# A change to a kernel

A Trainium2 kernel in Tile. Each change is traced through the code before it is run; then its result is given, and at the end why.

## The reference

~~~python
import numpy as np
import jax
import jax.numpy as jnp
def _softmax(x, axis=-1):
    return jax.nn.softmax(x, axis=axis)
def _gelu(x):
    return jax.nn.gelu(x, approximate=True)
def _silu(x):
    return jax.nn.silu(x)
def _sigmoid(x):
    return jax.nn.sigmoid(x)
def _layernorm(x, axis=-1, eps=1e-05):
    m = jnp.mean(x, axis=axis, keepdims=True)
    v = jnp.var(x, axis=axis, keepdims=True)
    return (x - m) / jnp.sqrt(v + eps)
def _scatter_add(tgt, idx, src, axis=0):
    return tgt.at[idx].add(src)
def _segment_sum(src, seg, n):
    return jax.ops.segment_sum(src, seg, n)
kernel_name = 'mk_seq_preln_d1_jaxref_r4_f75eec'
def setup_inputs(seed: int=0):
    np.random.seed(seed)
    _w = jnp.asarray
    def _L0_attn_setup():
        import jax, jax.numpy as jnp
        import numpy as np
        D_IN = 256
        D_OUT = 256
        key = jax.random.key(seed)
        kx, kq, kk, kv = jax.random.split(key, 4)
        x = jax.random.normal(kx, (4, 512, D_IN), dtype=jnp.float32)
        s = 1.0 / np.sqrt(D_IN)
        Wq = jax.random.uniform(kq, (D_IN, D_OUT), jnp.float32, -s, s)
        Wk = jax.random.uniform(kk, (D_IN, D_OUT), jnp.float32, -s, s)
        Wv = jax.random.uniform(kv, (D_IN, D_OUT), jnp.float32, -s, s)
        return {'x': x, 'Wq': Wq, 'Wk': Wk, 'Wv': Wv}
    _L0_attn_in = _L0_attn_setup()
    def _L0_ffn_setup():
        import jax, jax.numpy as jnp
        import numpy as np
        B, S, H = (2, 512, 256)
        E_ROUTED = 8
        TOP_K = 2
        I = 512
        key = jax.random.key(seed)
        ks = jax.random.split(key, 9)
        s = 0.02
        return {'x': jax.random.normal(ks[0], (B, S, H), dtype=jnp.float32), 'shared_gate': jax.random.normal(ks[1], (I, H), dtype=jnp.float32) * s, 'shared_up': jax.random.normal(ks[2], (I, H), dtype=jnp.float32) * s, 'shared_down': jax.random.normal(ks[3], (H, I), dtype=jnp.float32) * s, 'gate_w': jax.random.normal(ks[4], (E_ROUTED, H, I), dtype=jnp.float32) * s, 'up_w': jax.random.normal(ks[5], (E_ROUTED, H, I), dtype=jnp.float32) * s, 'down_w': jax.random.normal(ks[6], (E_ROUTED, I, H), dtype=jnp.float32) * s, 'router_w': jax.random.normal(ks[7], (E_ROUTED, H), dtype=jnp.float32) * s, 'routing_bias': jnp.zeros((E_ROUTED,), dtype=jnp.float32)}
    _L0_ffn_in = _L0_ffn_setup()
    _d = {'L0_attn_x': _L0_attn_in['x'], 'L0_attn_Wq': _L0_attn_in['Wq'], 'L0_attn_Wk': _L0_attn_in['Wk'], 'L0_attn_Wv': _L0_attn_in['Wv'], 'L0_ffn_shared_gate': _L0_ffn_in['shared_gate'], 'L0_ffn_shared_up': _L0_ffn_in['shared_up'], 'L0_ffn_shared_down': _L0_ffn_in['shared_down'], 'L0_ffn_gate_w': _L0_ffn_in['gate_w'], 'L0_ffn_up_w': _L0_ffn_in['up_w'], 'L0_ffn_down_w': _L0_ffn_in['down_w'], 'L0_ffn_router_w': _L0_ffn_in['router_w'], 'L0_ffn_routing_bias': _L0_ffn_in['routing_bias']}
    _x0 = _d['L0_attn_x']
    _d['L0_attn_x'] = jax.random.normal(jax.random.fold_in(jax.random.key(seed), 1), (8, 512, 256), dtype=_x0.dtype)
    del _x0
    return _d
def reference(L0_attn_x, L0_attn_Wq, L0_attn_Wk, L0_attn_Wv, L0_ffn_shared_gate, L0_ffn_shared_up, L0_ffn_shared_down, L0_ffn_gate_w, L0_ffn_up_w, L0_ffn_down_w, L0_ffn_router_w, L0_ffn_routing_bias):
    def _L0_attn_ref(x, Wq, Wk, Wv):
        import jax, jax.numpy as jnp
        import numpy as np
        D_IN = 256
        D_OUT = 256
        n = x.shape[1]
        q = jnp.einsum('bnd,de->bne', x, Wq)
        k = jnp.einsum('bnd,de->bne', x, Wk)
        v = jnp.einsum('bnd,de->bne', x, Wv)
        scores = jnp.einsum('bqe,bke->bqk', q, k)
        causal = jnp.tril(jnp.ones((n, n), dtype=bool))
        scores = jnp.where(causal, scores, -jnp.inf)
        attn = jax.nn.softmax(scores / jnp.sqrt(jnp.float32(k.shape[-1])), axis=-1)
        return jnp.einsum('bqk,bke->bqe', attn, v)
    def _L0_ffn_ref(x, shared_gate, shared_up, shared_down, gate_w, up_w, down_w, router_w, routing_bias):
        import jax, jax.numpy as jnp
        import numpy as np
        B, S, H = (2, 512, 256)
        E_ROUTED = 8
        TOP_K = 2
        I = 512
        b, s, h = x.shape
        shared = jnp.einsum('bsi,hi->bsh', jax.nn.silu(jnp.einsum('bsh,ih->bsi', x, shared_gate)) * jnp.einsum('bsh,ih->bsi', x, shared_up), shared_down)
        logits = jnp.einsum('bsh,eh->bse', x, router_w) + routing_bias
        probs = jax.nn.sigmoid(logits)
        scores, indices = jax.lax.top_k(probs, TOP_K)
        scores = scores / jnp.sum(scores, axis=-1, keepdims=True)
        t = b * s
        xf = x.reshape(t, h)
        idx = indices.reshape(t, TOP_K)
        sc = scores.reshape(t, TOP_K)
        w = jnp.zeros((t, E_ROUTED), dtype=x.dtype)
        w = w.at[jnp.arange(t)[:, None], idx].add(sc)
        g = jax.nn.silu(jnp.einsum('th,ehi->tei', xf, gate_w))
        u = jnp.einsum('th,ehi->tei', xf, up_w)
        combined = jnp.einsum('tei,eih,te->th', g * u, down_w, w)
        return shared + combined.reshape(b, s, h)
    x = L0_attn_x
    x = x + _L0_attn_ref(_layernorm(x, axis=-1), L0_attn_Wq, L0_attn_Wk, L0_attn_Wv)
    x = x + _L0_ffn_ref(_layernorm(x, axis=-1), L0_ffn_shared_gate, L0_ffn_shared_up, L0_ffn_shared_down, L0_ffn_gate_w, L0_ffn_up_w, L0_ffn_down_w, L0_ffn_router_w, L0_ffn_routing_bias)
    return x
_drawn_inputs = setup_inputs
def setup_inputs(seed=0):
    import zlib
    import numpy as np
    out = dict(_drawn_inputs(seed))
    spreads = {'L0_ffn_routing_bias': (0.0, 0.8)}
    factors = {'L0_ffn_gate_w': 3.398,
     'L0_ffn_up_w': 3.355,
     'L0_ffn_down_w': 3.355,
     'L0_ffn_router_w': 3.923,
     'L0_ffn_shared_gate': 2.858,
     'L0_ffn_shared_up': 2.692,
     'L0_ffn_shared_down': 2.703}
    for name, (base, spread) in spreads.items():
        noise = np.random.default_rng([zlib.crc32(name.encode()), seed]).standard_normal(out[name].shape)
        drawn = base * np.exp(spread * noise) if base else spread * noise
        out[name] = jnp.asarray(drawn.astype(out[name].dtype))
    for name, factor in factors.items():
        out[name] = (out[name] * factor).astype(out[name].dtype)
    return out
~~~

## The kernel

This version passes the check below. Lines that stand in the diff are not repeated here, as marked.

~~~python
from contextlib import ExitStack
import concourse.bass as bass
# ... lines 3 to 18 stand in the diff
    tc: tile.TileContext,
    x: bass.AP,
    wq: bass.AP,
    wk: bass.AP,
    wv: bass.AP,
    sh_gate: bass.AP,
    sh_up: bass.AP,
    sh_down: bass.AP,
    gate_w: bass.AP,
    up_w: bass.AP,
    down_w: bass.AP,
    router: bass.AP,
    r_bias: bass.AP,
    out: bass.AP,
):
# ... lines 34 to 60 stand in the diff
        nc.scalar.dma_start(out=t, in_=w.rearrange("(c p) e -> p c e", p=P))
        w_qkv.append(t)
    wq_sb, wk_sb, wv_sb = w_qkv
    r_sb = const.tile([P, ND, E], F32, tag="router", name="r_sb")
    nc.scalar.dma_start(out=r_sb, in_=router.rearrange("(c p) e -> p c e", p=P))
# ... lines 66 to 281 stand in the diff
    import concourse.tile as _tile
    from concourse import mybir as _mybir
    from concourse.bass_utils import run_bass_kernel_spmd as _run
    given = {k: _np.asarray(v) for k, v in inputs.items()}
    laid = {
        "x": given["L0_attn_x"],
        "wq": given["L0_attn_Wq"],
        "wk": given["L0_attn_Wk"],
        "wv": given["L0_attn_Wv"],
        "sh_gate": given["L0_ffn_shared_gate"].T,
        "sh_up": given["L0_ffn_shared_up"].T,
        "sh_down": given["L0_ffn_shared_down"].T,
        "gate_w": given["L0_ffn_gate_w"],
        "up_w": given["L0_ffn_up_w"],
        "down_w": given["L0_ffn_down_w"],
        "router": given["L0_ffn_router_w"].T,
        "r_bias": given["L0_ffn_routing_bias"].reshape(1, -1),
    }
    nc = _bacc.Bacc("TRN2", target_bir_lowering=False, num_devices=1)
    arrays, args = {}, []
    for name, a in laid.items():
        a = _np.ascontiguousarray(a)
        arrays[f"in_{name}_dram"] = a
        args.append(nc.dram_tensor(f"in_{name}_dram", a.shape, _mybir.dt.from_np(a.dtype), kind="ExternalInput").ap())
    out = nc.dram_tensor("out_0_dram", given["L0_attn_x"].shape, F32, kind="ExternalOutput").ap()
    with _tile.TileContext(nc) as tc:
        kernel_body(tc, *args, out)
    r = _run(nc, [arrays], core_ids=[0])
    return r.results[0]["out_0_dram"]
~~~

## The check

Each version is built for the chip and then run in the instruction-level simulator with its race detector on. The run must end, and the outputs must be finite and agree with the reference within bounds. A version can fail by a data race, a semaphore race, a deadlock, NaN or inf, wrong values, a read of memory that it has not written, or a refusal by the build. The simulator fills memory that was never written with NaN and refuses most reads of bytes that still belong to an earlier tile. Tile gives a tile its slot at its first write; tiles of one tag take their slots in the order in which the code first writes them, while other ready work may be reordered; a deadlock over slots is found when the kernel is built.

## Change 1, to the kernel above

~~~diff
--- before.py
+++ after.py
@@ -3,16 +3,19 @@
 import concourse.tile as tile
 from concourse import mybir
 from concourse.bass import ds, ts
-from concourse.masks import make_causal_mask, make_identity
+from concourse.masks import make_causal_mask, make_identity, make_upper_triangular
 from concourse._compat import with_exitstack
 F32 = mybir.dt.float32
+I32 = mybir.dt.int32
 AF = mybir.ActivationFunctionType
 ALU = mybir.AluOpType
 AX = mybir.AxisListType
 PSUM = bass.MemoryType.PSUM
+DRAM = bass.MemoryType.DRAM
 P = 128
 EPS = 1e-5
 MASKED = -1e30
+IN_TABLE = "the table's entries are worked out below from counts of tokens, and lie within these bounds for any counts"
 @with_exitstack
 def kernel_body(
     ctx: ExitStack,
@@ -34,27 +37,32 @@
     nc = tc.nc
     B, S, D = x.shape
     E, _, I = gate_w.shape
+    TOP = 2
     NT = S // P
     ND = D // P
     NI = I // P
     NALL = B * NT
+    T = B * S
+    NS = (TOP * T + E * (P - 1)) // P
+    OWN = T + P
+    SPARE = NS - TOP * T // P
+    ROWS = E * OWN + SPARE * P
+    WE = 2 * ND * I + NI * D
+    EARLY = B // 2
     RS = 1.0 / D ** 0.5
     assert D == 256, "the scale of the scores is a power of two, so it goes into q exactly"
     const = ctx.enter_context(tc.tile_pool(name="const", bufs=1))
     keep = ctx.enter_context(tc.tile_pool(name="keep", bufs=1))
-    weights = ctx.enter_context(tc.tile_pool(name="weights", bufs=3))
-    work = ctx.enter_context(tc.tile_pool(name="work", bufs=2))
     small = ctx.enter_context(tc.tile_pool(name="small", bufs=4))
+    dram = ctx.enter_context(tc.tile_pool(name="dram", bufs=1, space=DRAM))
     ps_t = ctx.enter_context(tc.tile_pool(name="ps_t", bufs=2, space=PSUM))
     ps_m = ctx.enter_context(tc.tile_pool(name="ps_m", bufs=4, space=PSUM))
     ps_o = ctx.enter_context(tc.tile_pool(name="ps_o", bufs=2, space=PSUM))
-    xs = [keep.tile([P, NT, D], F32, tag=f"x{b}", name=f"x{b}") for b in range(B)]
-    hTs = [keep.tile([P, ND, S], F32, tag=f"hT{b}", name=f"hT{b}") for b in range(B)]
-    def load_x(b):
-        src = x[b].rearrange("(c p) d -> p c d", p=P)
-        for c in range(NT):
-            nc.sync.dma_start(out=xs[b][:, c, :], in_=src[:, c, :])
-    load_x(0)
+    rows_h = dram.tile([ROWS, D], F32, tag="rows_h", name="rows_h")
+    rows_y = dram.tile([NS * P, D], F32, tag="rows_y", name="rows_y")
+    x2_d = [dram.tile([P, NT, D], F32, tag=f"x2d{b}", name=f"x2d{b}") for b in range(B)]
+    sh_d = [dram.tile([P, NT, D], F32, tag=f"shd{b}", name=f"shd{b}") for b in range(EARLY)]
+    hT_d = {b: dram.tile([P, ND, S], F32, tag=f"hTd{b}", name=f"hTd{b}") for b in range(EARLY, B)}
     w_qkv = []
     for n, w in (("q", wq), ("k", wk), ("v", wv)):
         t = const.tile([P, ND, D], F32, tag=f"w{n}", name=f"w{n}")
@@ -66,216 +74,416 @@
     bias_sb = const.tile([P, NT, E], F32, tag="bias", name="bias_sb")
     for c in range(NT):
         nc.scalar.dma_start(out=bias_sb[:, c, :], in_=r_bias.to_broadcast([P, E]))
-    for b in range(1, B):
-        load_x(b)
     ident = const.tile([P, P], F32, tag="ident", name="ident")
     make_identity(nc, ident)
     causal = const.tile([P, P], F32, tag="causal", name="causal")
     make_causal_mask(nc, causal, MASKED)
     minus_half = const.tile([P, NT], F32, tag="mhalf", name="minus_half")
     nc.gpsimd.memset(minus_half, -0.5)
-    order = const.tile([P, NALL, E], F32, tag="order", name="order")
+    before = const.tile([P, P], F32, tag="before", name="before")
+    make_upper_triangular(nc, before, 1.0, diag=False)
+    ones = const.tile([P, P], F32, tag="ones", name="ones")
+    nc.gpsimd.memset(ones, 1.0)
+    order = const.tile([P, NT, E], F32, tag="order", name="order")
+    base = const.tile([P, NT, E], F32, tag="base", name="base")
     for e in range(E):
         nc.gpsimd.memset(order[:, :, e : e + 1], float(E - e))
-    logits = keep.tile([P, NALL, E], F32, tag="logits", name="logits")
-    w_ffn = {}
-    def load_ffn(e):
-        g, u, d = (sh_gate, sh_up, sh_down) if e == 0 else (gate_w[e - 1], up_w[e - 1], down_w[e - 1])
-        wg = weights.tile([P, ND, I], F32, tag="wg", name=f"wg{e}")
-        wu = weights.tile([P, ND, I], F32, tag="wu", name=f"wu{e}")
-        wd = weights.tile([P, NI, D], F32, tag="wd", name=f"wd{e}")
-        nc.sync.dma_start(out=wg, in_=g.rearrange("(c p) i -> p c i", p=P))
-        nc.sync.dma_start(out=wu, in_=u.rearrange("(c p) i -> p c i", p=P))
-        nc.sync.dma_start(out=wd, in_=d.rearrange("(c p) h -> p c h", p=P))
-        w_ffn[e] = (wg, wu, wd)
-    def stats_of(mv, b, c):
+        nc.gpsimd.memset(base[:, :, e : e + 1], float(e * OWN))
+    steps = const.tile([P, E, NALL], F32, tag="steps", name="steps")
+    nc.gpsimd.iota(steps, pattern=[[0, E], [P, NALL]], base=0, channel_multiplier=0,
+                   allow_small_or_imprecise_dtypes=True)
+    slot_no = const.tile([P, NS, E], F32, tag="slot_no", name="slot_no")
+    nc.gpsimd.iota(slot_no, pattern=[[1, NS], [0, E]], base=0, channel_multiplier=0,
+                   allow_small_or_imprecise_dtypes=True)
+    zeros = const.tile([P, D], F32, tag="zeros", name="zeros")
+    nc.gpsimd.memset(zeros, 0.0)
+    for s in range(SPARE):
+        nc.scalar.dma_start(out=rows_h[ds(E * OWN + s * P, P), :], in_=zeros)
+    w_all = keep.tile([P, E * WE], F32, tag="w_all", name="w_all")
+    w_sh = keep.tile([P, WE], F32, tag="w_sh", name="w_sh")
+    def load_expert(dst, g, u, d):
+        gu = ND * I
+        nc.sync.dma_start(out=dst[:, :gu].rearrange("p (c i) -> p c i", c=ND), in_=g.rearrange("(c p) i -> p c i", p=P))
+        nc.sync.dma_start(out=dst[:, gu : 2 * gu].rearrange("p (c i) -> p c i", c=ND), in_=u.rearrange("(c p) i -> p c i", p=P))
+        nc.sync.dma_start(out=dst[:, 2 * gu :].rearrange("p (c h) -> p c h", c=NI), in_=d.rearrange("(c p) h -> p c h", p=P))
+    run = keep.tile([P, NT + 1, E], F32, tag="run", name="run")
+    nc.gpsimd.memset(run, 0.0)
+    hots = [keep.tile([P, NALL, E], F32, tag=f"hot{r}", name=f"hot{r}") for r in range(TOP)]
+    tops = [keep.tile([P, NALL], F32, tag=f"top{r}", name=f"top{r}") for r in range(TOP)]
+    slots = [keep.tile([P, NALL], F32, tag=f"slot{r}", name=f"slot{r}") for r in range(TOP)]
+    def stats_of(mv, src, c):
         st = small.tile([P, 6], F32, tag="bnst", name="bnst")
-        nc.vector.bn_stats(out=st, in_=xs[b][:, c, :])
+        nc.vector.bn_stats(out=st, in_=src)
         nc.vector.bn_aggr(out=mv[:, c, :], in_=st)
-    def normalized_T(mv, b, dst):
+    def rstd_of(mv):
         var = small.tile([P, NT], F32, tag="var", name="var")
         nc.vector.tensor_scalar_add(var, mv[:, :, 1], EPS)
         rstd = small.tile([P, NT], F32, tag="rstd", name="rstd")
         nc.gpsimd.tensor_tensor(out=rstd, in0=var, in1=minus_half, op=ALU.pow)
-        xn = work.tile([P, NT, D], F32, tag="xn", name="xn")
-        for c in range(NT):
-            nc.vector.tensor_scalar(
-                out=xn[:, c, :], in0=xs[b][:, c, :],
-                scalar1=mv[:, c, 0:1], scalar2=rstd[:, c : c + 1],
-                op0=ALU.subtract, op1=ALU.mult,
-            )
-        for k in range(ND):
-            pt = ps_t.tile([P, S], F32, tag="t", name="pt")
-            for c in range(NT):
-                nc.tensor.transpose(pt[:, ts(c, P)], xn[:, c, ts(k, P)], ident)
-            nc.scalar.copy(dst[:, k, :], pt)
-    def project(b):
-        mv = small.tile([P, NT, 2], F32, tag="mv", name="mv")
-        for c in range(NT):
-            stats_of(mv, b, c)
-        xT = work.tile([P, ND, S], F32, tag="xT", name="xT")
-        normalized_T(mv, b, xT)
-        qT = work.tile([P, ND, S], F32, tag="qT", name="qT")
-        kT = work.tile([P, ND, S], F32, tag="kT", name="kT")
-        v = work.tile([P, NT, D], F32, tag="v", name="v")
-        for w, dst in ((wq_sb, qT), (wk_sb, kT)):
-            for m in range(ND):
-                pm = ps_m.tile([P, S], F32, tag="m", name="pm")
+        return rstd
+    with ExitStack() as first:
+        work = first.enter_context(tc.tile_pool(name="work", bufs=2))
+        def load_x(b):
+            t = work.tile([P, NT, D], F32, tag="x", name=f"x{b}", bufs=2)
+            src = x[b].rearrange("(c p) d -> p c d", p=P)
+            for c in range(NT):
+                nc.sync.dma_start(out=t[:, c, :], in_=src[:, c, :])
+            return t
+        def normalized_T(mv, xb, dst, tag, bufs):
+            rstd = rstd_of(mv)
+            rows = []
+            for c in range(NT):
+                xn = work.tile([P, D], F32, tag=tag, name=tag, bufs=bufs)
+                nc.vector.tensor_scalar(
+                    out=xn, in0=xb[:, c, :],
+                    scalar1=mv[:, c, 0:1], scalar2=rstd[:, c : c + 1],
+                    op0=ALU.subtract, op1=ALU.mult,
+                )
+                rows.append(xn)
+            for k in range(ND):
+                pt = ps_t.tile([P, S], F32, tag="t", name="pt")
+                for c in range(NT):
+                    nc.tensor.transpose(pt[:, ts(c, P)], rows[c][:, ts(k, P)], ident)
+                nc.scalar.copy(dst[:, k, :], pt)
+            return rows
+        def project(xb):
+            mv = small.tile([P, NT, 2], F32, tag="mv", name="mv")
+            for c in range(NT):
+                stats_of(mv, xb[:, c, :], c)
+            xT = work.tile([P, ND, S], F32, tag="xT", name="xT", bufs=1)
+            normalized_T(mv, xb, xT, "xn", 4)
+            qT = work.tile([P, ND, S], F32, tag="qT", name="qT")
+            kT = work.tile([P, ND, S], F32, tag="kT", name="kT")
+            v = work.tile([P, NT, D], F32, tag="v", name="v")
+            for w, dst in ((wq_sb, qT), (wk_sb, kT)):
+                for m in range(ND):
+                    pm = ps_m.tile([P, S], F32, tag="m", name="pm")
+                    for k in range(ND):
+                        nc.tensor.matmul(
+                            pm, lhsT=w[:, k, ts(m, P)], rhs=xT[:, k, :],
+                            start=(k == 0), stop=(k == ND - 1),
+                        )
+                    if dst is qT:
+                        nc.scalar.activation(dst[:, m, :], pm, AF.Copy, scale=RS)
+                    else:
+                        nc.vector.tensor_copy(dst[:, m, :], pm)
+            for c in range(NT):
+                pm = ps_m.tile([P, D], F32, tag="m", name="pm")
                 for k in range(ND):
                     nc.tensor.matmul(
-                        pm, lhsT=w[:, k, ts(m, P)], rhs=xT[:, k, :],
+                        pm, lhsT=xT[:, k, ts(c, P)], rhs=wv_sb[:, k, :],
                         start=(k == 0), stop=(k == ND - 1),
                     )
-                if dst is qT:
-                    nc.scalar.activation(dst[:, m, :], pm, AF.Copy, scale=RS)
-                else:
-                    nc.vector.tensor_copy(dst[:, m, :], pm)
-        for c in range(NT):
-            pm = ps_m.tile([P, D], F32, tag="m", name="pm")
+                nc.vector.tensor_copy(v[:, c, :], pm)
+            return qT, kT, v
+        def scores(i, qT, kT):
+            n = (i + 1) * P
+            sc = ps_m.tile([P, S], F32, tag="m", name="sc")
             for k in range(ND):
                 nc.tensor.matmul(
-                    pm, lhsT=xT[:, k, ts(c, P)], rhs=wv_sb[:, k, :],
+                    sc[:, :n], lhsT=qT[:, k, ts(i, P)], rhs=kT[:, k, :n],
                     start=(k == 0), stop=(k == ND - 1),
                 )
-            nc.vector.tensor_copy(v[:, c, :], pm)
-        return qT, kT, v
-    def scores(i, qT, kT):
-        n = (i + 1) * P
-        sc = ps_m.tile([P, S], F32, tag="m", name="sc")
+            nc.vector.tensor_tensor(out=sc[:, ts(i, P)], in0=sc[:, ts(i, P)], in1=causal, op=ALU.add)
+            top = small.tile([P, 1], F32, tag="top", name="top")
+            nc.vector.tensor_reduce(out=top, in_=sc[:, :n], axis=AX.X, op=ALU.max, negate=True)
+            ex = work.tile([P, S], F32, tag="ex", name="ex")
+            tot = small.tile([P, 1], F32, tag="tot", name="tot")
+            nc.scalar.activation(ex[:, :n], sc[:, :n], AF.Exp, bias=top, accum_out=tot)
+            inv = small.tile([P, 1], F32, tag="inv", name="inv")
+            nc.vector.reciprocal(inv, tot)
+            return ex, inv
+        def attend(xb, i, ex, inv, v, mv):
+            n = (i + 1) * P
+            pt = ps_t.tile([P, S], F32, tag="t", name="pt")
+            for j in range(i + 1):
+                nc.tensor.transpose(pt[:, ts(j, P)], ex[:, ts(j, P)], ident)
+            exT = work.tile([P, S], F32, tag="exT", name="exT")
+            nc.scalar.copy(exT[:, :n], pt[:, :n])
+            av = ps_o.tile([P, D], F32, tag="o", name="av")
+            for j in range(i + 1):
+                nc.tensor.matmul(
+                    av, lhsT=exT[:, ts(j, P)], rhs=v[:, j, :], start=(j == 0), stop=(j == i)
+                )
+            nc.vector.scalar_tensor_tensor(
+                out=xb[:, i, :], in0=av, scalar=inv, in1=xb[:, i, :], op0=ALU.mult, op1=ALU.add
+            )
+            stats_of(mv, xb[:, i, :], i)
+        def route(b, hT):
+            pl = ps_o.tile([P, NT, E], F32, tag="o", name="pl")
+            for c in range(NT):
+                for k in range(ND):
+                    nc.tensor.matmul(
+                        pl[:, c, :], lhsT=hT[:, k, ts(c, P)], rhs=r_sb[:, k, :],
+                        start=(k == 0), stop=(k == ND - 1),
+                    )
+            wide = [P, NT, E]
+            prob = small.tile(wide, F32, tag="prob", name="prob")
+            nc.vector.tensor_tensor(out=prob, in0=pl, in1=bias_sb, op=ALU.add)
+            nc.scalar.activation(prob, prob, AF.Exp, scale=-1.0)
+            nc.vector.tensor_scalar_add(prob, prob, 1.0)
+            nc.vector.reciprocal(prob, prob)
+            here = ts(b, NT)
+            for r in range(TOP):
+                top, hot = tops[r][:, here], hots[r][:, here, :]
+                nc.vector.tensor_reduce(out=top, in_=prob, axis=AX.X, op=ALU.max)
+                nc.vector.tensor_tensor(
+                    out=hot, in0=prob, in1=top.unsqueeze(2).to_broadcast(wide), op=ALU.is_equal
+                )
+                nc.vector.tensor_tensor(out=hot, in0=hot, in1=order, op=ALU.mult)
+                win = small.tile([P, NT], F32, tag="win", name="win")
+                nc.vector.tensor_reduce(out=win, in_=hot, axis=AX.X, op=ALU.max)
+                nc.vector.tensor_tensor(
+                    out=hot, in0=order, in1=win.unsqueeze(2).to_broadcast(wide), op=ALU.is_equal
+                )
+                if r == 0:
+                    nc.vector.scalar_tensor_tensor(
+                        out=prob, in0=hot, scalar=-2.0, in1=prob, op0=ALU.mult, op1=ALU.add
+                    )
+            mask = small.tile(wide, F32, tag="mask", name="mask")
+            nc.vector.tensor_tensor(out=mask, in0=hots[0][:, here, :], in1=hots[1][:, here, :], op=ALU.add)
+            if b:
+                nc.vector.tensor_copy(run[:, 0, :], run[:, NT, :])
+            for c in range(NT):
+                nc.vector.tensor_tensor(out=run[:, c + 1, :], in0=run[:, c, :], in1=mask[:, c, :], op=ALU.add)
+            pp = ps_o.tile(wide, F32, tag="o", name="pp")
+            nc.tensor.matmul(pp, lhsT=before, rhs=mask, start=True, stop=False)
+            nc.tensor.matmul(pp, lhsT=ones, rhs=run[:, :NT, :], start=False, stop=True)
+            place = small.tile(wide, F32, tag="place", name="place")
+            nc.vector.tensor_tensor(out=place, in0=pp, in1=base, op=ALU.add)
+            at = small.tile([P, TOP, NT], I32, tag="at", name="at")
+            for r in range(TOP):
+                pick = small.tile(wide, F32, tag="pick", name="pick")
+                nc.vector.tensor_tensor(out=pick, in0=place, in1=hots[r][:, here, :], op=ALU.mult)
+                nc.vector.tensor_reduce(out=slots[r][:, here], in_=pick, axis=AX.X, op=ALU.add)
+                nc.vector.tensor_copy(at[:, r, :], slots[r][:, here])
+            return at
+        def dispatch(at, rows):
+            for c in range(NT):
+                for r in range(TOP):
+                    nc.gpsimd.indirect_dma_start(
+                        out=rows_h[:, :], out_offset=bass.IndirectOffsetOnAxis(ap=at[:, r, c : c + 1], axis=0),
+                        in_=rows[c], in_offset=None,
+                    )
+        def shared_beside(b, half, hT):
+            n = S // 2
+            at = ds(half * n, n)
+            gu = ND * I
+            hid = work.tile([P, NI, n], F32, tag="hid", name="hid", bufs=1)
+            for m in range(NI):
+                pg = ps_m.tile([P, 2, n], F32, tag="m", name="pg")
+                for w in range(2):
+                    for k in range(ND):
+                        nc.tensor.matmul(
+                            pg[:, w, :], lhsT=w_sh[:, ds(w * gu + k * I + m * P, P)], rhs=hT[:, k, at],
+                            start=(k == 0), stop=(k == ND - 1),
+                        )
+                sg = work.tile([P, n], F32, tag="sg", name="sg")
+                nc.scalar.activation(sg, pg[:, 0, :], AF.Tanh, scale=0.5)
+                nc.vector.scalar_tensor_tensor(
+                    out=sg, in0=sg, scalar=1.0, in1=pg[:, 0, :], op0=ALU.add, op1=ALU.mult
+                )
+                nc.vector.tensor_tensor(out=hid[:, m, :], in0=pg[:, 1, :], in1=sg, op=ALU.mult)
+            for j in range(n // P):
+                po = ps_o.tile([P, D], F32, tag="o", name="po")
+                for m in range(NI):
+                    nc.tensor.matmul(
+                        po, lhsT=hid[:, m, ts(j, P)], rhs=w_sh[:, ds(2 * gu + m * D, D)],
+                        start=(m == 0), stop=(m == NI - 1),
+                    )
+                sh = work.tile([P, D], F32, tag="sh", name="sh")
+                nc.scalar.activation(sh, po, AF.Copy, scale=0.5)
+                nc.sync.dma_start(out=sh_d[b][:, half * (n // P) + j, :], in_=sh)
+        xb = load_x(0)
+        made = project(xb)
+        load_expert(w_sh, sh_gate, sh_up, sh_down)
+        waiting = []
+        for b in range(B):
+            qT, kT, v = made
+            nxt = load_x(b + 1) if b + 1 < B else None
+            if b < E:
+                load_expert(w_all[:, ts(b, WE)], gate_w[b], up_w[b], down_w[b])
+            mv = small.tile([P, NT, 2], F32, tag="mv2", name="mv2")
+            sc = scores(0, qT, kT)
+            for i in range(NT):
+                ahead = scores(i + 1, qT, kT) if i + 1 < NT else None
+                if ahead is None and nxt is not None:
+                    made = project(nxt)
+                attend(xb, i, *sc, v, mv)
+                sc = ahead
+            nc.sync.dma_start(out=x2_d[b], in_=xb)
+            hT = work.tile([P, ND, S], F32, tag="hT", name="hT", bufs=3)
+            rows = normalized_T(mv, xb, hT, "hn", 8)
+            dispatch(route(b, hT), rows)
+            if b < EARLY:
+                waiting += [(b, 0, hT), (b, 1, hT)]
+            else:
+                nc.sync.dma_start(out=hT_d[b], in_=hT)
+            if waiting:
+                shared_beside(*waiting.pop(0))
+            xb = nxt
+        while waiting:
+            shared_beside(*waiting.pop(0))
+    plan = ctx.enter_context(tc.tile_pool(name="plan", bufs=1))
+    pc = ps_o.tile([P, E], F32, tag="o", name="pc")
+    nc.tensor.matmul(pc, lhsT=ones, rhs=run[:, NT, :], start=True, stop=True)
+    count = plan.tile([P, E], F32, tag="count", name="count")
+    nc.vector.tensor_copy(count, pc)
+    blank = plan.tile([P, E], I32, tag="blank", name="blank")
+    nc.vector.tensor_tensor(out=blank, in0=count, in1=base[:, 0, :], op=ALU.add)
+    for e in range(E):
+        row = nc.sync.value_load(blank[0:1, e : e + 1])
+        row = nc.s_assert_within(row, e * OWN, e * OWN + T, skip_runtime_bounds_check_because=IN_TABLE)
+        nc.sync.dma_start(out=rows_h[ds(row, P), :], in_=zeros)
+    more = plan.tile([P, E, NALL], F32, tag="more", name="more")
+    nc.vector.tensor_tensor(
+        out=more, in0=count.unsqueeze(2).to_broadcast([P, E, NALL]), in1=steps, op=ALU.is_gt
+    )
+    tiles = plan.tile([P, E], F32, tag="tiles", name="tiles")
+    nc.vector.tensor_reduce(out=tiles, in_=more, axis=AX.X, op=ALU.add)
+    ends = plan.tile([P, E], F32, tag="ends", name="ends")
+    nc.vector.tensor_tensor_scan(ends, ones[:, :E], tiles, 0.0, ALU.mult, ALU.add)
+    by_tile = [P, NS, E]
+    past = plan.tile(by_tile, F32, tag="past", name="past")
+    nc.vector.tensor_tensor(out=past, in0=ends.unsqueeze(1).to_broadcast(by_tile), in1=slot_no, op=ALU.is_le)
+    whose = plan.tile([P, NS], F32, tag="whose", name="whose")
+    nc.vector.tensor_reduce(out=whose, in_=past, axis=AX.X, op=ALU.add)
+    nc.vector.tensor_tensor(out=past, in0=past, in1=tiles.unsqueeze(1).to_broadcast(by_tile), op=ALU.mult)
+    start = plan.tile([P, NS], F32, tag="start", name="start")
+    nc.vector.tensor_reduce(out=start, in_=past, axis=AX.X, op=ALU.add)
+    nc.vector.tensor_tensor(out=start, in0=slot_no[:, :, 0], in1=start, op=ALU.subtract)
+    nc.vector.tensor_scalar(out=start, in0=start, scalar1=float(P), scalar2=None, op0=ALU.mult)
+    table = plan.tile([P, 2, NS], I32, tag="table", name="table")
+    nc.vector.scalar_tensor_tensor(
+        out=table[:, 0, :], in0=whose, scalar=float(OWN), in1=start, op0=ALU.mult, op1=ALU.add
+    )
+    nc.vector.tensor_scalar(
+        out=table[:, 1, :], in0=whose, scalar1=float(E - 1), scalar2=float(WE), op0=ALU.min, op1=ALU.mult
+    )
+    wide = [P, NALL, E]
+    shift = plan.tile([P, E], F32, tag="shift", name="shift")
+    nc.vector.tensor_tensor(out=shift, in0=ends, in1=tiles, op=ALU.subtract)
+    nc.vector.scalar_tensor_tensor(
+        out=shift, in0=shift, scalar=float(P), in1=base[:, 0, :], op0=ALU.mult, op1=ALU.subtract
+    )
+    both = plan.tile([P, NALL], F32, tag="both", name="both")
+    nc.vector.tensor_tensor(out=both, in0=tops[0], in1=tops[1], op=ALU.add)
+    nc.vector.reciprocal(both, both)
+    lies = []
+    for r in range(TOP):
+        moved = plan.tile(wide, F32, tag="moved", name="moved")
+        nc.vector.tensor_tensor(out=moved, in0=hots[r], in1=shift.unsqueeze(1).to_broadcast(wide), op=ALU.mult)
+        by = plan.tile([P, NALL], F32, tag="by", name="by")
+        nc.vector.tensor_reduce(out=by, in_=moved, axis=AX.X, op=ALU.add)
+        lie = plan.tile([P, NALL], I32, tag=f"lie{r}", name=f"lie{r}")
+        nc.vector.tensor_tensor(out=lie, in0=slots[r], in1=by, op=ALU.add)
+        nc.vector.tensor_tensor(out=tops[r], in0=tops[r], in1=both, op=ALU.mult)
+        lies.append(lie)
+    late = ctx.enter_context(tc.tile_pool(name="late", bufs=2))
+    gu = ND * I
+    def fetch(t):
+        row = nc.sync.value_load(table[0:1, 0, t : t + 1])
+        row = nc.s_assert_within(row, 0, ROWS - P, skip_runtime_bounds_check_because=IN_TABLE)
+        h = late.tile([P, D], F32, tag="h", name="h", bufs=4)
+        nc.sync.dma_start(out=h, in_=rows_h[ds(row, P), :])
+        return h
+    def expert_up(t, h):
+        w = nc.tensor.value_load(table[0:1, 1, t : t + 1])
+        w = nc.s_assert_within(w, 0, (E - 1) * WE, skip_runtime_bounds_check_because=IN_TABLE)
+        pt = ps_t.tile([P, D], F32, tag="t", name="pt")
         for k in range(ND):
-            nc.tensor.matmul(
-                sc[:, :n], lhsT=qT[:, k, ts(i, P)], rhs=kT[:, k, :n],
-                start=(k == 0), stop=(k == ND - 1),
-            )
-        nc.vector.tensor_tensor(out=sc[:, ts(i, P)], in0=sc[:, ts(i, P)], in1=causal, op=ALU.add)
-        top = small.tile([P, 1], F32, tag="top", name="top")
-        nc.vector.tensor_reduce(out=top, in_=sc[:, :n], axis=AX.X, op=ALU.max, negate=True)
-        ex = work.tile([P, S], F32, tag="ex", name="ex", bufs=3)
-        tot = small.tile([P, 1], F32, tag="tot", name="tot")
-        nc.scalar.activation(ex[:, :n], sc[:, :n], AF.Exp, bias=top, accum_out=tot)
-        inv = small.tile([P, 1], F32, tag="inv", name="inv")
-        nc.vector.reciprocal(inv, tot)
-        return ex, inv
-    def attend(b, i, ex, inv, v, mv):
-        n = (i + 1) * P
-        pt = ps_t.tile([P, S], F32, tag="t", name="pt")
-        for j in range(i + 1):
-            nc.tensor.transpose(pt[:, ts(j, P)], ex[:, ts(j, P)], ident)
-        exT = work.tile([P, S], F32, tag="exT", name="exT")
-        nc.scalar.copy(exT[:, :n], pt[:, :n])
-        av = ps_o.tile([P, D], F32, tag="o", name="av")
-        for j in range(i + 1):
-            nc.tensor.matmul(
-                av, lhsT=exT[:, ts(j, P)], rhs=v[:, j, :], start=(j == 0), stop=(j == i)
-            )
-        nc.vector.scalar_tensor_tensor(
-            out=xs[b][:, i, :], in0=av, scalar=inv, in1=xs[b][:, i, :], op0=ALU.mult, op1=ALU.add
-        )
-        stats_of(mv, b, i)
-    def route(b):
-        pl = ps_o.tile([P, NT, E], F32, tag="o", name="pl")
-        for c in range(NT):
+            nc.tensor.transpose(pt[:, ts(k, P)], h[:, ts(k, P)], ident)
+        hT = late.tile([P, D], F32, tag="hTt", name="hTt")
+        nc.scalar.copy(hT, pt)
+        pg = ps_m.tile([P, I], F32, tag="m", name="pg")
+        pu = ps_m.tile([P, I], F32, tag="m", name="pu")
+        for dst, off in ((pg, 0), (pu, gu)):
             for k in range(ND):
                 nc.tensor.matmul(
-                    pl[:, c, :], lhsT=hTs[b][:, k, ts(c, P)], rhs=r_sb[:, k, :],
+                    dst, lhsT=hT[:, ts(k, P)], rhs=w_all[:, ds(w + (off + k * I), I)],
                     start=(k == 0), stop=(k == ND - 1),
                 )
-        nc.vector.tensor_tensor(out=logits[:, ts(b, NT), :], in0=pl, in1=bias_sb, op=ALU.add)
-    made = project(0)
-    for e in range(3):
-        load_ffn(e)
-    for b in range(B):
-        qT, kT, v = made
-        mv = small.tile([P, NT, 2], F32, tag="mv2", name="mv2")
-        sc = scores(0, qT, kT)
-        for i in range(NT):
-            ahead = scores(i + 1, qT, kT) if i + 1 < NT else None
-            if ahead is None and b + 1 < B:
-                made = project(b + 1)
-            attend(b, i, *sc, v, mv)
-            sc = ahead
-        normalized_T(mv, b, hTs[b])
-        route(b)
-    wide = [P, NALL, E]
-    prob = keep.tile(wide, F32, tag="prob", name="prob")
-    nc.scalar.activation(prob, logits, AF.Exp, scale=-1.0)
-    nc.vector.tensor_scalar_add(prob, prob, 1.0)
-    nc.vector.reciprocal(prob, prob)
-    tops, hots = [], []
-    for r in range(2):
-        top = keep.tile([P, NALL], F32, tag=f"top{r}", name=f"top{r}")
-        nc.vector.tensor_reduce(out=top, in_=prob, axis=AX.X, op=ALU.max)
-        hot = keep.tile(wide, F32, tag=f"hot{r}", name=f"hot{r}")
-        nc.vector.tensor_tensor(
-            out=hot, in0=prob, in1=top.unsqueeze(2).to_broadcast(wide), op=ALU.is_equal
-        )
-        nc.vector.tensor_tensor(out=hot, in0=hot, in1=order, op=ALU.mult)
-        first = keep.tile([P, NALL], F32, tag=f"first{r}", name=f"first{r}")
-        nc.vector.tensor_reduce(out=first, in_=hot, axis=AX.X, op=ALU.max)
-        nc.vector.tensor_tensor(
-            out=hot, in0=order, in1=first.unsqueeze(2).to_broadcast(wide), op=ALU.is_equal
-        )
-        if r == 0:
-            nc.vector.scalar_tensor_tensor(
-                out=prob, in0=hot, scalar=-2.0, in1=prob, op0=ALU.mult, op1=ALU.add
+        sg = late.tile([P, I], F32, tag="sgt", name="sgt")
+        nc.scalar.activation(sg, pg, AF.Silu)
+        hid = late.tile([P, I], F32, tag="hidt", name="hidt")
+        nc.vector.tensor_tensor(out=hid, in0=pu, in1=sg, op=ALU.mult)
+        return w, hid
+    def expert_down(t, w, hid):
+        pt = ps_t.tile([P, I], F32, tag="t", name="pt")
+        for m in range(NI):
+            nc.tensor.transpose(pt[:, ts(m, P)], hid[:, ts(m, P)], ident)
+        hidT = late.tile([P, I], F32, tag="hidT", name="hidT")
+        nc.vector.tensor_copy(hidT, pt)
+        po = ps_o.tile([P, D], F32, tag="o", name="po")
+        for m in range(NI):
+            nc.tensor.matmul(
+                po, lhsT=hidT[:, ts(m, P)], rhs=w_all[:, ds(w + (2 * gu + m * D), D)],
+                start=(m == 0), stop=(m == NI - 1),
             )
-        tops.append(top)
-        hots.append(hot)
-    both = keep.tile([P, NALL], F32, tag="both", name="both")
-    nc.vector.tensor_tensor(out=both, in0=tops[0], in1=tops[1], op=ALU.add)
-    nc.vector.reciprocal(both, both)
-    for top, hot in zip(tops, hots):
-        nc.vector.tensor_tensor(out=top, in0=top, in1=both, op=ALU.mult)
-        nc.vector.tensor_tensor(
-            out=hot, in0=hot, in1=top.unsqueeze(2).to_broadcast(wide), op=ALU.mult
-        )
-    share = keep.tile(wide, F32, tag="share", name="share")
-    nc.vector.tensor_tensor(out=share, in0=hots[0], in1=hots[1], op=ALU.add)
-    def hidden(e, b):
-        wg, wu, _ = w_ffn[e]
-        hid = work.tile([P, NI, S], F32, tag="hid", name="hid")
+        y = late.tile([P, D], F32, tag="y", name="y", bufs=3)
+        nc.vector.tensor_copy(y, po)
+        nc.sync.dma_start(out=rows_y[ts(t, P), :], in_=y)
+    AHEAD = 3
+    fetched = [fetch(t) for t in range(AHEAD)]
+    pending = None
+    for t in range(NS):
+        if t + AHEAD < NS:
+            fetched.append(fetch(t + AHEAD))
+        up = expert_up(t, fetched[t])
+        if pending is not None:
+            expert_down(*pending)
+        pending = (t, *up)
+    expert_down(*pending)
+    def hidden(b):
+        hT = late.tile([P, ND, S], F32, tag="hTl", name="hTl")
+        nc.sync.dma_start(out=hT, in_=hT_d[b])
+        hid = late.tile([P, NI, S], F32, tag="hidl", name="hidl")
         for m in range(NI):
             pg = ps_m.tile([P, S], F32, tag="m", name="pg")
             pu = ps_m.tile([P, S], F32, tag="m", name="pu")
-            for w, dst in ((wg, pg), (wu, pu)):
+            for dst, off in ((pg, 0), (pu, gu)):
                 for k in range(ND):
                     nc.tensor.matmul(
-                        dst, lhsT=w[:, k, ts(m, P)], rhs=hTs[b][:, k, :],
+                        dst, lhsT=w_sh[:, ds(off + k * I + m * P, P)], rhs=hT[:, k, :],
                         start=(k == 0), stop=(k == ND - 1),
                     )
-            sg = work.tile([P, S], F32, tag="sg", name="sg", bufs=3)
+            sg = late.tile([P, S], F32, tag="sgl", name="sgl", bufs=3)
             nc.scalar.activation(sg, pg, AF.Silu)
             nc.vector.tensor_tensor(out=hid[:, m, :], in0=pu, in1=sg, op=ALU.mult)
         return hid
-    def down(e, b, hid):
-        wd = w_ffn[e][2]
+    def total(b, c, sh):
+        n = b * NT + c
+        x2 = late.tile([P, D], F32, tag="x2", name="x2", bufs=3)
+        nc.sync.dma_start(out=x2, in_=x2_d[b][:, c, :])
+        for r in range(TOP):
+            g = late.tile([P, D], F32, tag=f"g{r}", name=f"g{r}", bufs=3)
+            nc.gpsimd.indirect_dma_start(
+                out=g, out_offset=None, in_=rows_y[:, :],
+                in_offset=bass.IndirectOffsetOnAxis(ap=lies[r][:, n : n + 1], axis=0),
+            )
+            nc.vector.scalar_tensor_tensor(
+                out=x2, in0=g, scalar=tops[r][:, n : n + 1], in1=x2, op0=ALU.mult, op1=ALU.add
+            )
+        nc.vector.tensor_tensor(out=x2, in0=sh, in1=x2, op=ALU.add)
+        nc.sync.dma_start(out=out[b, ts(c, P), :], in_=x2)
+    def early_total(b, c):
+        sh = late.tile([P, D], F32, tag="shl", name="shl", bufs=3)
+        nc.sync.dma_start(out=sh, in_=sh_d[b][:, c, :])
+        total(b, c, sh)
+    def down(b, hid):
         for c in range(NT):
             po = ps_o.tile([P, D], F32, tag="o", name="po")
             for m in range(NI):
                 nc.tensor.matmul(
-                    po, lhsT=hid[:, m, ts(c, P)], rhs=wd[:, m, :],
+                    po, lhsT=hid[:, m, ts(c, P)], rhs=w_sh[:, ds(2 * gu + m * D, D)],
                     start=(m == 0), stop=(m == NI - 1),
                 )
-            acc = xs[b][:, c, :]
-            if e == 0:
-                nc.vector.tensor_tensor(out=acc, in0=po, in1=acc, op=ALU.add)
-            else:
-                nc.vector.scalar_tensor_tensor(
-                    out=acc, in0=po, scalar=share[:, b * NT + c, e - 1 : e], in1=acc,
-                    op0=ALU.mult, op1=ALU.add,
-                )
-            if e == E:
-                nc.sync.dma_start(out=out[b, ts(c, P), :], in_=acc)
-    pending = None
-    for e in range(E + 1):
-        for b in range(B):
-            hid = hidden(e, b)
-            if pending is not None:
-                down(*pending)
-            pending = (e, b, hid)
-            if b == 0 and 3 <= e + 2 <= E:
-                load_ffn(e + 2)
-    down(*pending)
+            total(b, c, po)
+    for b in range(EARLY, B):
+        hid = hidden(b)
+        for c in range(NT):
+            early_total(b - EARLY, c)
+        down(b, hid)
 def kernel(**inputs):
     import numpy as _np
     import concourse.bacc as _bacc
~~~

### Trace

1. The diff, hunk by hunk.
   - Imports gain `make_upper_triangular`, `I32` and `DRAM`.
   - Sizes: T=4096, NS=(8192+1016)//128=71, OWN=4224, SPARE=71-64=7, ROWS=8*4224+896=34688, WE=2048+1024=3072, EARLY=4.
   - A DRAM pool holds `rows_h`, `rows_y`, `x2_d`, `sh_d`, `hT_d`. New constants are `before`, `ones`, `base`, `steps`, `slot_no`, `zeros`.
   - `w_all`, `w_sh`, `run`, `hots`, `tops`, `slots` are kept. x, hT and hn become rotating `work` tags.
   - `route` computes places; `dispatch` scatters rows; `shared_beside` runs the shared expert for batches 0 to 3.
   - After `work` closes, `plan` makes tables, a 71-tile expert loop uses register offsets, and `total` gathers the results.

2. SBUF during the first phase, bytes per partition.
   - const: 6144+64+128+512+512+32+512+512+128+128+1024+2272+1024 = 12992.
   - keep: 98304+12288+160+2048+256+256 = 113312.
   - small: ten tags of 32 and four of 128, times 4, = 3328.
   - work: x 8192, xn 4096, xT 4096, qT 8192, kT 8192, v 8192, ex 4096, exT 4096, hT 12288, hn 8192, hid 4096, sg 2048, sh 2048 = 77824.
   - Total 207456. The Trainium skill's SBUF page leaves about 208 KiB, 212992, after the descriptor scratch. The margin is about 5,400 bytes.
   - The later pools replace 77824 by late 64512 plus plan about 6200, which is less.

3. PSUM: tags `t` 2, `m` 4, `o` 2 make 8 banks. `pg` as [P,2,256] is 2048 bytes, one bank. Does the second half's start destroy the first? The Trainium skill's PSUM page says a start clears bits, not data, and group 0 has ended before group 1 begins. `pl` likewise has sequential groups. `pp` starts once and accumulates with `start=False` over the same columns, so it sums.

4. Places. `before` with `diag=False` is 1 where column > row, so `before.T @ mask` counts earlier tokens in the chunk. `run[:, 0]` is zero at b=0; `run[c+1]=run[c]+mask[c]`; the ones matmul adds all earlier chunks. At b=1 `run[:,0]` takes `run[:,4]`, after the b=0 matmul's tracked read. Adding `base` gives e*4224+position. The values stay below 2^24, so fp32 is exact. `hots` are one-hot because `order` has distinct values, and each (token, rank) gets a unique row. Repeated scatter indices therefore do not occur.

5. Are fetched `rows_h` rows all written? Expert e has rows [0,count) from the scatters. The blank writes 128 zero rows from e*4224+count, ending at most at e*4224+4224. Tiles are the steps j with count > 128j, thus ceil(count/128); the last ends at most at count+127. Count 0 takes no tile. Example: count 1025 gives 9 tiles, rows to 1151, with the blank covering 1025 to 1152.

6. Unused tile numbers. The total lies between 64 and 71. With 64, t=70 gives `whose`=8, start=(70-64)*128=768, row 33792+768=34560=ROWS-P. The seven spare zero blocks cover it. `min(whose, 7)*WE` keeps the weight offset at most 21504. With t=0, `whose` counts leading experts with ends<=0, only those without tiles. The scan is 1*state+tiles, a cumulative sum.

7. Gather positions: `shift`=(ends-tiles)*128-base, plus `slots`=base+position, gives the tile start times 128 plus position, at most 9087. `rows_y` has 71*128=9088 rows and every t writes its 128. No unwritten read follows. The gates are `tops[r]*1/(top0+top1)`, used with matching `lies[r]`.

8. DRAM ordering. Scatter outputs name `rows_h[:, :]`, the blanks and fetches name a register slice, and the gather names all of `rows_y[:, :]`. The DMA page warns that queue order does not order two DMAs. These are pool tiles, so their write-write and write-read pairs get semaphore waits from Tile's access history. The spare zero writes precede the first scatter in that same tile.

9. Does hT with 3 buffers stall? `waiting` after b=0: (0,1). After b=1: (1,0),(1,1). After b=2: (1,1),(2,0),(2,1). After b=3: (2,0),(2,1),(3,0),(3,1), with hT2 and hT3 live. At b=4, hT4 takes the third slot, hT1 having finished; (2,0) is popped. At b=5, hT5 is written while (2,1) and hT3 are still queued. A strict rotation would wait for hT2, whose last reader comes later. Slots are, however, taken from a free pool at first write. hT4's accessors are route(4) and the store to `hT_d[4]`, both earlier, so its slot serves hT5. Then (2,1) runs and hT2 goes; b=6 and 7 have room.

10. Other rotations.
   - x: two slots; x(b+1) needs x(b-1), finished after hn and the store.
   - xn: four rows precede their transposes, with four slots. hn: eight hold two batches of scatters.
   - ex: ex(i) and ex(i+1), two slots. `m`: two score banks plus a projection bank.
   - h: h_t to h_t+3, four slots. hidt: up(t+1) writes before down(t), two slots, enough.
   - hidl: one hid at a time, with `early_total` using other tags. `po` in `down` waits only for gathers and loads.

11. Shared half: sg=(1+tanh(g/2))*g is 2*silu(g), and `scale=0.5` on output restores it. Offsets w*2048/2, with gu=1024, k*512 and m*128, match the `(c i)` layout; the down part starts at 2*gu=2048, m*256. The `sh_d` chunk index half*2+j runs 0 to 3 for all four batches. A correction to the first offset: it is w*1024 exactly.

12. Operands. `scalar_tensor_tensor` and `tensor_tensor` each read one PSUM tensor; all start at partition 0. GpSimd touches no PSUM. Indirect DMAs are on GpSimd, without a cast. The E=8 experts load for b<8, covering all of `w_all`. Registers: 79 loads on sync and 71 on tensor, each with a short use; allocation is automatic, though the printed lines cannot show its peak.

13. Weighing. No step reaches a failure. The riskiest access is hT5 at b=5, closed by hT4's earlier store and the free-pool slot choice; next comes the fetch at row 34560, closed by SPARE=7. Residual doubt is the register pressure and the dynamic DRAM tracking. The forecast is that the version should pass.

Verdict before the run: it passes the check (chance of passing: 82 in 100).

### Result

The version passed the check. It also gave the right result on a Trainium2 chip.

## Why change 1 passed

A near version produced NaN or inf:

~~~text
NonfiniteError: rows_h_75 has 17152 nan elements, 52.34375%
~~~

From that version to this one (the hunks that bear on the fault; one other is left out):

~~~diff
--- before.py
+++ after.py
@@ -45,5 +45,7 @@
     T = B * S
     NS = (TOP * T + E * (P - 1)) // P
-    ROWS = E * T + NS * P
+    OWN = T + P
+    SPARE = NS - TOP * T // P
+    ROWS = E * OWN + SPARE * P
     WE = 2 * ND * I + NI * D
     EARLY = B // 2
@@ -87,5 +89,5 @@
     for e in range(E):
         nc.gpsimd.memset(order[:, :, e : e + 1], float(E - e))
-        nc.gpsimd.memset(base[:, :, e : e + 1], float(e * T))
+        nc.gpsimd.memset(base[:, :, e : e + 1], float(e * OWN))
     steps = const.tile([P, E, NALL], F32, tag="steps", name="steps")
     nc.gpsimd.iota(steps, pattern=[[0, E], [P, NALL]], base=0, channel_multiplier=0,
@@ -94,4 +96,8 @@
     nc.gpsimd.iota(slot_no, pattern=[[1, NS], [0, E]], base=0, channel_multiplier=0,
                    allow_small_or_imprecise_dtypes=True)
+    zeros = const.tile([P, D], F32, tag="zeros", name="zeros")
+    nc.gpsimd.memset(zeros, 0.0)
+    for s in range(SPARE):
+        nc.scalar.dma_start(out=rows_h[ds(E * OWN + s * P, P), :], in_=zeros)
     w_all = keep.tile([P, E * WE], F32, tag="w_all", name="w_all")
     w_sh = keep.tile([P, WE], F32, tag="w_sh", name="w_sh")
@@ -316,31 +322,39 @@
             if waiting:
                 shared_beside(*waiting.pop(0))
+            xb = nxt
         while waiting:
             shared_beside(*waiting.pop(0))
+    plan = ctx.enter_context(tc.tile_pool(name="plan", bufs=1))
     pc = ps_o.tile([P, E], F32, tag="o", name="pc")
     nc.tensor.matmul(pc, lhsT=ones, rhs=run[:, NT, :], start=True, stop=True)
-    count = keep.tile([P, E], F32, tag="count", name="count")
+    count = plan.tile([P, E], F32, tag="count", name="count")
     nc.vector.tensor_copy(count, pc)
-    more = keep.tile([P, E, NALL], F32, tag="more", name="more")
+    blank = plan.tile([P, E], I32, tag="blank", name="blank")
+    nc.vector.tensor_tensor(out=blank, in0=count, in1=base[:, 0, :], op=ALU.add)
+    for e in range(E):
+        row = nc.sync.value_load(blank[0:1, e : e + 1])
+        row = nc.s_assert_within(row, e * OWN, e * OWN + T, skip_runtime_bounds_check_because=IN_TABLE)
+        nc.sync.dma_start(out=rows_h[ds(row, P), :], in_=zeros)
+    more = plan.tile([P, E, NALL], F32, tag="more", name="more")
     nc.vector.tensor_tensor(
         out=more, in0=count.unsqueeze(2).to_broadcast([P, E, NALL]), in1=steps, op=ALU.is_gt
     )
-    tiles = keep.tile([P, E], F32, tag="tiles", name="tiles")
+    tiles = plan.tile([P, E], F32, tag="tiles", name="tiles")
     nc.vector.tensor_reduce(out=tiles, in_=more, axis=AX.X, op=ALU.add)
-    ends = keep.tile([P, E], F32, tag="ends", name="ends")
+    ends = plan.tile([P, E], F32, tag="ends", name="ends")
     nc.vector.tensor_tensor_scan(ends, ones[:, :E], tiles, 0.0, ALU.mult, ALU.add)
     by_tile = [P, NS, E]
-    past = keep.tile(by_tile, F32, tag="past", name="past")
+    past = plan.tile(by_tile, F32, tag="past", name="past")
     nc.vector.tensor_tensor(out=past, in0=ends.unsqueeze(1).to_broadcast(by_tile), in1=slot_no, op=ALU.is_le)
-    whose = keep.tile([P, NS], F32, tag="whose", name="whose")
+    whose = plan.tile([P, NS], F32, tag="whose", name="whose")
     nc.vector.tensor_reduce(out=whose, in_=past, axis=AX.X, op=ALU.add)
     nc.vector.tensor_tensor(out=past, in0=past, in1=tiles.unsqueeze(1).to_broadcast(by_tile), op=ALU.mult)
-    start = keep.tile([P, NS], F32, tag="start", name="start")
+    start = plan.tile([P, NS], F32, tag="start", name="start")
     nc.vector.tensor_reduce(out=start, in_=past, axis=AX.X, op=ALU.add)
     nc.vector.tensor_tensor(out=start, in0=slot_no[:, :, 0], in1=start, op=ALU.subtract)
     nc.vector.tensor_scalar(out=start, in0=start, scalar1=float(P), scalar2=None, op0=ALU.mult)
-    table = keep.tile([P, 2, NS], I32, tag="table", name="table")
+    table = plan.tile([P, 2, NS], I32, tag="table", name="table")
     nc.vector.scalar_tensor_tensor(
-        out=table[:, 0, :], in0=whose, scalar=float(T), in1=start, op0=ALU.mult, op1=ALU.add
+        out=table[:, 0, :], in0=whose, scalar=float(OWN), in1=start, op0=ALU.mult, op1=ALU.add
     )
     nc.vector.tensor_scalar(
~~~

It could most easily break in the padding of a partly filled expert tile. `fetch` always reads 128 rows with `in_=rows_h[ds(row, P), :]`, but the scatters fill only an expert's first `count` rows.

The near version shows this. Its message gives 17152 NaN elements, which is 17152/256 = 67 rows of a 128-row read, so 61 rows were written. That fits the last tile of an expert whose count leaves 61 over 128. The message names no instruction, but in the printed code only `fetch` reads `rows_h`. A wholly spare tile would be 100% NaN.

Here `nc.sync.dma_start(out=rows_h[ds(row, P), :], in_=zeros)` zeroes 128 rows from `e * OWN + count`, past the end of the last tile. `OWN = T + P` keeps that write out of the next expert's rows even at count 4096. The seven `SPARE` blocks cover tile numbers beyond the last expert; the last block starts at row 34560 and ends at row 34687. Padding rows get finite results that no `lies` entry names.

The deciding rule, that the simulator fills never-written memory with NaN, comes from the stated check, and the message shows it for `rows_h`.

The diff also adds `xb = nxt`. One hunk is not printed, so whether the near version advanced `xb` in another way cannot be told, and the effect of that line alone was not run.

The trace in hindsight. The forecast was right. Step 5 decided it: it proved that the blank covers the tail of the last tile (count 1025, nine tiles, rows 1025 to 1152). Step 6 did the same for tile numbers 64 to 70. The recount agrees: 71 tiles, 34688 rows, 207456 bytes with about 5,400 to spare, and 79 and 71 register loads. Step 13 ranked `hT` at b=5 first, while the near run broke at step 5's place. Step 9 rested on Tile's free-pool slot choice; the build's pass settles that no slot deadlock arises. Register allocation, doubted in steps 12 and 13, is settled by the build. The pass with the race detector found no unordered DRAM access for these inputs; the chip run also gave the right result.

To carry over. When a change groups rows by a data-dependent count and reads them back in fixed 128-row tiles, check who writes the rows from the count to the tile's end and the wholly unused tiles, and that such padding writes cannot reach the next group's rows.
